# A change to a kernel

A Trainium2 kernel in raw Bass. Each change is traced through the code before it is run; then its result is given, and at the end why.

## The inputs

From the reference program:

~~~python
kernel_name = 'mk_macaron_d1_jaxref_r4_9f8d67'
~~~

The reference program's inputs, by name, type and shape:

~~~text
L0_attn_x: float32 [1, 4096, 256]
L0_attn_Wq: float32 [256, 256]
L0_attn_bq: float32 [256]
L0_attn_Wk: float32 [256, 256]
L0_attn_bk: float32 [256]
L0_attn_Wv: float32 [256, 256]
L0_attn_bv: float32 [256]
L0_attn_Wo: float32 [256, 256]
L0_attn_bo: float32 [256]
L0_ffn_router_weight: float32 [256, 8]
L0_ffn_gate_up_proj: float32 [8, 256, 512]
L0_ffn_gate_up_proj_bias: float32 [8, 512]
L0_ffn_down_proj: float32 [8, 256, 256]
L0_ffn_down_proj_bias: float32 [8, 256]
~~~

## The kernel

This version passes the check below. Parts that the changes do not touch are left out, as marked.

~~~python
from contextlib import ExitStack
import concourse.bass as bass
from concourse import mybir
ALU = mybir.AluOpType
ACT = mybir.ActivationFunctionType
AX = mybir.AxisListType
F32 = mybir.dt.float32
F32R = mybir.dt.float32r
BF16 = mybir.dt.bfloat16
I32 = mybir.dt.int32
U32 = mybir.dt.uint32
P = 128
T, H = 4096, 256
NT = T // P
NG = NT // 2
KC = H // P
E, I = 8, 256
# ... lines 18 to 22 left out
NS = T * TOPK // P + E
NP = NS // 2
FULL = T * TOPK // P + E - 1
RING = 4
# ... lines 27 to 33 left out
MASKED = -3.0e38
SKIP = 16384.0
WEIGHTS_AT = {2: 0, 5: 1, 8: 2, 11: 3, 14: 4}
LOADS_AT = {5: 2, 8: 3, 11: 4, 14: 5}
C_ID, C_UP, C_BLK = 0, P, 2 * P
C_COS = 3 * P
C_SIN = C_COS + NT
C_P = C_SIN + NT * ROT
C_EPS = C_P + 2
C_E = C_EPS + 1
NCONST = C_E + E
NB = H
Q32, Q64 = 32, 64
# ... lines 47 to 52 stand in the diff
def repeat(eng, count, body):
    body(0)
    with eng.Fori(1, count) as it:
        body(it)
def stages(eng, step):
    for g in range(4):
        step(g, g, 0)
    with eng.Fori(1, NG // 4 - 1) as it:
        for j in range(4):
            step(it * 4 + j, j, it)
    for g in range(NG - 4, NG):
        step(g, g % 4, g // 4)
class Steps:
    def __init__(self, eng, sem, passed):
        self.eng, self.sem, self.passed, self.n, self.done_in_body = eng, sem, passed, 0, 0
    def hold(self):
        self.eng.sem_inc(self.passed, 1)
    def mark(self, ins):
        self.n = self.n + 1
        self.done_in_body += 1
        ins.then_inc(self.sem, 1)
        return self.n
    def need(self, n):
        self.eng.wait_ge(self.sem, n)
    def done(self, ins):
        self.need(self.mark(ins))
# ... lines 79 to 98 left out
def build(nc, x, Wq, bq, Wk, bk, Wv, bv, Wo, bo, Wr, Wup, bup, Wdn, bdn, consts, out):
# ... lines 100 to 102 left out
    def sem(name):
        return ctx.enter_context(nc.semaphore(name))
    def scratch(name, shape, dt=F32):
        return nc.dram_tensor(name, shape, dt).ap()
    with ctx:
# ... lines 108 to 119 left out
        xT = [sb(f"xT_{h}", [P, 2, 2, KC, P], F32R) for h in ("hi", "lo")]
# ... lines 121 to 131 left out
        slot_gate = sb("slot_gate", [P, RING, 2], F32)
# ... lines 133 to 140 left out
        ps = ctx.enter_context(nc.psum_tensor("ps", [P, 8, 512], F32))
        ident = cst[:, C_ID:C_ID + P]
        def area(at, *shape, dt=F32):
# ... lines 144 to 146 left out
            words = n // 2 if dt is BF16 else n
            assert at + words <= WORK
            v = work[:, at:at + words]
            if dt is not F32:
# ... lines 151 to 166 left out
        xg = area(0, RING, 2, H + 1)
# ... lines 168 to 170 left out
        ysb = area(4616, RING, 2, H)
# ... lines 172 to 190 left out
        qin = area(3136, 4, 2, H)
        iint = area(6208, 256, dt=I32)
        bstage = area(2304, NB)
        x_loaded = [sem(f"x_loaded{c}") for c in range(4)]
        consts_loaded = sem("consts_loaded")
        router_loaded = sem("router_loaded")
        out_w_loaded = sem("out_w_loaded")
        raw_loaded = [sem(f"raw_loaded{b}") for b in range(2)]
        raw_hi = sem("raw_hi")
        raw_lo = sem("raw_lo")
        folded = sem("folded")
        up_hi = sem("up_hi")
        qk_loaded, qk_folded, qk_hi, qk_lo = sem("qk_loaded"), sem("qk_folded"), sem("qk_hi"), sem("qk_lo")
# ... lines 204 to 210 stand in the diff
        pool_step = sem("pool_step")
        pool_passed = sem("pool_passed")
        dve_passed = sem("dve_passed")
        class Norm:
            def __init__(self, n):
                s = self.s = lambda name: sem(f"{name}{n}")
                self.var, self.sd, self.norm_in, self.xn = s("var"), s("sd"), s("norm_in"), s("xn")
                self.x_T, self.x_hi, self.x_lo = s("x_T"), s("x_hi"), s("x_lo")
        class Layer(Norm):
            def __init__(self, n):
                super().__init__(n)
                s = self.s
# ... lines 223 to 229 left out
                self.hot_used, self.routed = s("hot_used"), s("routed")
                self.ones_in = s("ones_in")
                self.gathered = [s(f"gathered_{k}") for k in range(RING)]
                self.scattered = [s(f"scattered_{k}") for k in range(RING)]
                self.gu, self.glu, self.act = s("gu"), s("glu"), s("act")
                self.a_T, self.a_hi, self.a_lo = s("a_T"), s("a_hi"), s("a_lo")
                self.y_ps, self.y_sb = s("y_ps"), s("y_sb")
                self.y_loaded = [s(f"y_loaded_{j}") for j in range(4 if n else 2)]
                self.y_used = s("y_used")
        L = [Layer(0), Layer(1)]
        A = Norm(2)
        qk_ps, qk_sb, rot_parts, rot_done = sem("qk_ps"), sem("qk_sb"), sem("rot_parts"), sem("rot_done")
        xn_hi, xn_lo, rot_cos = sem("xn_hi"), sem("xn_lo"), sem("rot_cos")
        k_hi, k_lo, g_used = sem("k_hi"), sem("k_lo"), sem("g_used")
        q_stored = [sem("q_stored_a"), sem("q_stored_b")]
        q_loaded = [sem(f"q_loaded_{j}") for j in range(4)]
        mid_pe, mid_dve, m_hi, m_lo = sem("mid_pe"), sem("mid_dve"), sem("m_hi"), sem("m_lo")
        q_T, q_hi, q_lo, o_ps, x_done = sem("q_T"), sem("q_hi"), sem("q_lo"), sem("o_ps"), sem("x_done")
        out_stored = sem("out_stored")
        block = ctx.enter_context(nc.Block())
        x_v = x.rearrange("b (p i) h -> p (b i) h", p=P)
        out_v = out.rearrange("b (p i) h -> p (b i) h", p=P)
        xn_v = [d.rearrange("(p i) h -> p i h", p=P) for d in xn_dram]
# ... lines 253 to 258 stand in the diff
                    area(w, 2, QK, NS * 2, dt=BF16).rearrange("p v k (j r) -> p v k j r", r=2))
        @block.sync
        def _(sp):
            sp.dma_start(cst[:, :], consts).then_inc(consts_loaded, 16)
            def load_x(c):
                sp.dma_start(xs[:, 8 * c:8 * c + 8, :], x_v[:, 8 * c:8 * c + 8, :]).then_inc(x_loaded[c], 16)
            load_x(0)
            load_x(1)
            def load_raw(e, b):
                sp.dma_start(raw[:, b, 0:KC * F].rearrange("p (c f) -> p c f", c=KC),
                             Wup[bass.ds(e, 1)].rearrange("a (c p) f -> p (a c) f", p=P)).then_inc(raw_loaded[b], 16)
                sp.dma_start(first_row[:, b, :], Wup[bass.ds(e, 1), 0:1, :].rearrange("a r f -> (a r) f").to_broadcast(
                    [P, F])).then_inc(raw_loaded[b], 16)
                sp.dma_start(up_bias[:, b, :], bup[bass.ds(e, 1)]).then_inc(raw_loaded[b], 16)
                sp.dma_start(raw[:, b, KC * F:KC * (F + H)].rearrange("p (c f) -> p c f", c=KC),
# ... lines 274 to 276 left out
            load_raw(1, 1)
            load_x(3)
            def load_folded(dst, w, w_bias, loaded):
                sp.dma_start(dst[:, 1, :], w[P:2 * P, :]).then_inc(loaded, 16)
                sp.dma_start(dst[1:P, 0, :], w[1:P, :]).then_inc(loaded, 16)
                sp.dma_start(dst[0:1, 0, :], w_bias.rearrange("(a o) -> a o", a=1)).then_inc(loaded, 16)
            for g in range(NG):
                sp.wait_ge(L[0].xn, g + 1)
                sp.dma_start(pair(xn_v[0], g)[:, :, 0:H - 1], xn_f[g % 4][:, :, 1:H]).then_inc(L[0].xn_stored[g % 4], 16)
                if g in LOADS_AT:
                    sp.wait_ge(raw_lo, LOADS_AT[g] - 1)
                    load_raw(LOADS_AT[g], LOADS_AT[g] % 2)
# ... lines 289 to 295 stand in the diff
            sp.dma_start(first_row[:, 1, 0:H], Wv[0:1, :].to_broadcast([P, H])).then_inc(qk_loaded, 16)
            def wait_scattered(n):
                for k in range(RING):
                    sp.wait_ge(L[n].scattered[k], 16 * sum(halves(s) for s in range(k, NP, RING)))
            wait_scattered(0)
            for b in range(2):
                sp.dma_start(ybuf[:, b], pair(y_v[0], b)).then_inc(L[0].y_loaded[b], 16)
            sp.wait_ge(qk_lo, 1)
            load_folded(wv, Wv, bv, out_w_loaded)
            sp.dma_start(wo, Wo.rearrange("(c p) o -> p c o", p=P)).then_inc(out_w_loaded, 16)
            with sp.Fori(0, NG // 2 - 1) as it:
                for b in range(2):
                    g = it * 2 + b
                    sp.wait_ge(L[0].y_used, g + 1)
                    sp.dma_start(ybuf[:, b], pair(y_v[0], g + 2)).then_inc(L[0].y_loaded[b], 16)
            for b in range(2):
                sp.wait_ge(q_stored[b], 16 * (NG // 2))
            sp.wait_ge(g_used, NG)
            for j in range(4):
                sp.dma_start(qin[:, j], pair(q_dram, j)).then_inc(q_loaded[j], 16)
            with sp.Fori(0, NG // 4 - 1) as it:
                for j in range(4):
                    g = it * 4 + j
                    sp.wait_ge(q_T, g + 1)
                    sp.dma_start(qin[:, j], pair(q_dram, g + 4)).then_inc(q_loaded[j], 16)
            wait_scattered(1)
            for j in range(4):
                sp.dma_start(ybuf[:, j], pair(y_v[1], j)).then_inc(L[1].y_loaded[j], 16)
            def finish(g, j, more):
                sp.wait_ge(L[1].y_used, g + 1)
                if more:
                    sp.dma_start(ybuf[:, j], pair(y_v[1], g + 4)).then_inc(L[1].y_loaded[j], 16)
                sp.dma_start(pair(out_v, g), pair(xs, g)).then_inc(out_stored, 16)
            with sp.Fori(0, NG // 4 - 1) as it:
                for j in range(4):
                    finish(it * 4 + j, j, True)
            for j in range(4):
                finish(NG - 4 + j, j, False)
            sp.wait_ge(out_stored, 16 * NG)
        @block.gpsimd
        def _(pool):
            st = Steps(pool, pool_step, pool_passed)
            pool.dma_start(wr[:, :, :], Wr.rearrange("(c p) e -> p c e", p=P)).then_inc(router_loaded, 16)
            numbers_v = numbers[:, :].rearrange("p (n k) -> p n k", k=2)
            def make_iotas():
                for k, (dst, n, pattern, base) in enumerate((
                        (iotaS, P, [[1, P], [0, 2]], 0),
                        (iotaJ, NS, [[1, NS], [0, 2]], 0),
# ... lines 344 to 350 stand in the diff
                for a in range(KC):
                    for f in range(0, dst.shape[-1], H):
                        ins = nc.gpsimd.tensor_tensor(dst[:, a, f:f + H], src[:, a, f:f + H],
                                                      hi[:, a, f:f + H].bitcast(F32), ALU.subtract)
                return ins
            for e in range(E):
                b = e % 2
                pool.wait_ge(up_hi, 2 * e + 2)
                low(up_w[1][:, :, e, :], raw[:, b, 0:KC * F].rearrange("p (c f) -> p c f", c=KC), up_w[0][:, :, e, :])
                pool.wait_ge(raw_hi, e + 1)
                low(dn_w[1][:, :, e, :], raw[:, b, KC * F:KC * (F + H)].rearrange("p (c f) -> p c f", c=KC),
                    dn_w[0][:, :, e, :]).then_inc(raw_lo, 1)
            def experts(n):
                l = L[n]
                for stored in l.xn_stored:
                    pool.wait_ge(stored, 16 * (NG // len(l.xn_stored)))
                pool.wait_ge(l.gates_stored, 16)
                pool.wait_ge(l.hot_used, NQC)
                nc.gpsimd.memset(xg[:, :, :, 0:1], 1.0).then_inc(l.ones_in, 1)
                pool.wait_ge(l.routed, 1)
                def gather(s):
                    k = s % RING
# ... lines 373 to 383 stand in the diff
                                                oob_is_err=False).then_inc(l.scattered[k], 16)
                for s in range(RING):
# ... lines 386 to 392 stand in the diff
                for s in range(NP - 2, NP):
                    scatter(s)
            experts(0)
            pool.wait_ge(qk_hi, 1)
            low(qk_w[1], qk_raw, qk_w[0]).then_inc(qk_lo, 1)
            def first_pass(g, j, it):
                b = j % 2
                last = isinstance(g, int) and g >= NG - 2
                if not last:
                    v = qk[:, b].rearrange("p u (h j c) -> p u h j c", j=HD // 2, c=2)
                    pool.wait_ge(rot_cos, g + 1)
                    pool.wait_ge(rot_parts, g + 1)
                    r, i = v[:, :, :, 0:ROT, 0], v[:, :, :, 0:ROT, 1]
                    nc.gpsimd.tensor_tensor(r, r, rotr, ALU.subtract)
                    nc.gpsimd.tensor_tensor(i, i, roti, ALU.add).then_inc(rot_done, 1)
                pool.wait_ge(xn_hi, g + 1)
                for u in range(2):
                    ins = nc.gpsimd.tensor_tensor(xn1[1][:, b, u, 0:H], xn_a[:, j, u],
                                                  xn1[0][:, b, u, 0:H].bitcast(F32), ALU.subtract)
                ins.then_inc(xn_lo, 1)
                if not last:
                    pool.wait_ge(k_hi, g + 1)
                    for u in range(2):
                        ins = nc.gpsimd.tensor_tensor(aT[1][:, u].rearrange("p c k -> p (c k)"), qk[:, b, u, H:2 * H],
                                                      aT[0][:, u].rearrange("p c k -> p (c k)").bitcast(F32), ALU.subtract)
# ... lines 418 to 426 left out
        def _(act):
            def bias_row(e, b):
# ... lines 429 to 431 left out
                nc.scalar.activation(into[:, :, 0], rows[:, :, 0], ACT.Copy)
                nc.scalar.activation(into[:, :, 1], rows[:, :, 1], ACT.Copy, bias=1.0).then_inc(bias_in, 1)
            def high_up(e, b, c):
                act.wait_ge(bias_in, e + 1)
                nc.scalar.activation(up_w[0][:, c, e, :], raw[:, b, c * F:(c + 1) * F], ACT.Copy).then_inc(up_hi, 1)
            def high_down(e, b):
                nc.scalar.activation(dn_w[0][:, :, e, :], raw[:, b, KC * F:KC * (F + H)].rearrange("p (c f) -> p c f", c=KC),
                                     ACT.Copy).then_inc(raw_hi, 1)
# ... lines 440 to 465 left out
            def xn_out(l, n, g, b):
                act.wait_ge(l.xn_T, g + 1)
                if n == 1:
                    act.dma_start(pair(xn_v[n], g)[:, :, 0:H - 1], xn_r[:, b, :, 1:H]).then_inc(l.xn_stored[b], 16)
                nc.scalar.activation(xTf[:, b], ps[:, b, :].rearrange("p (u c t) -> p u c t", u=2, c=KC),
                                     ACT.Copy).then_inc(l.xn_Tsb, 1)
            def logits_out(l, g, b):
                act.wait_ge(l.logits, g + 1)
                nc.scalar.activation(pair(logit, g), ps[:, 6 + b, 0:2 * E].rearrange("p (u e) -> p u e", u=2),
                                     ACT.Copy).then_inc(l.logit_sb, 1)
            def norm_step(l, n, g, b, first=False):
                if n == 1 and not (isinstance(g, int) and g == NG - 1):
                    sqrt_var(l, 1 - b, g + 1)
                xn_out(l, n, g, b)
                if not first:
# ... lines 481 to 487 stand in the diff
            for g in range(NG):
                if g % 4 == 1 and g + 3 < NG:
                    span_sqrt(g // 4 + 1)
                if g + 1 < NG:
                    k = (g + 1) % 4
                    wait(act, L[0].xn_stored[k], 16 * ((g + 1) // 4))
                    span_normalise(g + 1)
                norm_step(L[0], 0, g, g % 2, first=g == 0)
                if g in WEIGHTS_AT:
                    e = WEIGHTS_AT[g]
                    bias_row(e, e % 2)
                    for c in range(KC):
# ... lines 500 to 510 left out
            def gates(n):
# ... lines 512 to 519 left out
                for ch in range(NQC):
                    act.wait_ge(l.hot_tile, ch + 1)
                    if ch >= 2:
                        act.wait_ge(l.hot_used, ch - 1)
                    _, ht, values = hot(ch % 2)
                    nc.scalar.activation(values[:, 1], ht, ACT.Copy, scale=cst[:, C_P:C_P + 1]).then_inc(l.hot_hi, 1)
                    if ch == 1:
                        act.wait_ge(l.names_T, 1)
                        nc.scalar.activation(expert[:, :], ps[0:1, 5, 0:NS], ACT.Copy).then_inc(l.names, 1)
                    if n == 0 and ch == 2:
                        bias_row(7, 1)
                    if n == 0 and ch in (3, 4):
                        high_up(7, 1, ch - 3)
# ... lines 533 to 540 stand in the diff
                def a_hi(s, b):
                    act.wait_ge(l.a_T, s + 1)
                    wait(act, l.y_ps, s - 1)
                    n = halves(s)
                    nc.scalar.activation(aTb[b][0][:, 0:n],
                                         ps[:, 6, :].rearrange("p (u c t) -> p u c t", u=2, c=KC)[:, 0:n], ACT.Copy).then_inc(l.a_hi, 1)
                def half_glu(s, b, u):
                    if u == 0:
                        wait(act, l.act, s - 1)
                    act.wait_ge(l.gu, s * 2 + u + 1)
                    nc.scalar.activation(glu[:, b, u, :],
                                         ps[:, 2 + 2 * b + u, :].rearrange("p (f c) -> p f c", c=2)[:, :, 0],
                                         ACT.Gelu_apprx_sigmoid).then_inc(l.glu, 1)
# ... lines 554 to 564 stand in the diff
                        x_hi(s + 1, 1 - b)
                    half_glu(s, b, 0)
                    if halves(s) == 2:
                        half_glu(s, b, 1)
# ... lines 569 to 575 stand in the diff
                def body(it):
                    for d in range(RING):
                        step(it * RING + 1 + d, d, it)
                body(0)
# ... lines 580 to 590 stand in the diff
            nc.scalar.activation(qk_w[0][:, :, :], qk_raw, ACT.Copy).then_inc(qk_hi, 1)
            def xT_high(g, b):
                act.wait_ge(A.x_T, g + 1)
                nc.scalar.activation(xT[0][:, b], ps[:, b, :].rearrange("p (u c t) -> p u c t", u=2, c=KC),
                                     ACT.Copy).then_inc(A.x_hi, 1)
            def qk_out(g, b, k):
                wait(act, q_stored[b], 16 * k)
                wait(act, k_lo, g - 1)
                for u in range(2):
                    act.wait_ge(qk_ps, g * 2 + u + 1)
                    ins = nc.scalar.activation(qk[:, b, u, :], ps[:, 2 + 2 * b + u, :], ACT.Copy)
                ins.then_inc(qk_sb, 1)
            def xn_high(g, j):
                wait(act, g_used, g - 1)
                nc.scalar.activation(xn1[0][:, j % 2, :, 0:H], xn_a[:, j], ACT.Copy).then_inc(xn_hi, 1)
            def scale_cos(g, b):
                act.wait_ge(qk_sb, g + 1)
                for u in range(2):
                    w = qk[:, b, u, :].rearrange("p (h j c) -> p h j c", j=HD // 2, c=2)
                    ins = nc.scalar.activation(w[:, :, 0, :], w[:, :, 0, :], ACT.Copy,
# ... lines 611 to 614 left out
            def k_high(g, b):
                act.wait_ge(rot_done, g + 1)
                wait(act, g_used, g)
                nc.scalar.activation(aT[0].rearrange("p u c k -> p u (c k)"), qk[:, b, :, H:2 * H],
                                     ACT.Copy).then_inc(k_hi, 1)
            def first_pass(g, j, it):
                b, static = j % 2, isinstance(g, int)
                if not (static and g >= NG):
                    wait(act, xn_lo, g - 3)
# ... lines 624 to 640 left out
            def q_high(g, b):
                act.wait_ge(q_T, g + 1)
                nc.scalar.activation(xT[0][:, b], ps[:, 2 + b, :].rearrange("p (u c t) -> p u c t", u=2, c=KC),
                                     ACT.Copy).then_inc(q_hi, 1)
# ... lines 645 to 647 left out
            nc.scalar.activation(qk_w[0][:, :, 0:H], ps[:, 4, :].rearrange("p (a o) -> p a o", a=KC),
                                 ACT.Copy).then_inc(m_hi, 1)
            q_high(2, 0)
            sqrt_var(L[1], 0, 0)
            def second_pass(g, j, it):
                b = j % 2
                static = isinstance(g, int)
# ... lines 655 to 662 left out
        def _(pe):
            def transpose4(bank, src, n=2):
                for u in range(n):
                    for c in range(KC):
                        k = (u * KC + c) * P
                        ins = nc.tensor.transpose(ps[:, bank, k:k + P], src[:, u, c * P:(c + 1) * P], ident)
# ... lines 669 to 679 left out
            def xn_transpose(l, g, j):
                pe.wait_ge(l.xn, g + 1)
                transpose4(j % 2, xn_r[:, j % 2] if l is L[1] else xn_f[j]).then_inc(l.xn_T, 1)
# ... lines 683 to 689 left out
            def layer_norm_loop(l):
                xn_transpose(l, 0, 0)
                def step(g, j, it):
                    if not (isinstance(g, int) and g == NG - 1):
# ... lines 694 to 696 left out
            def route(l):
# ... lines 698 to 703 left out
                for c in range(NQC):
# ... lines 705 to 713 left out
                    if c == 0:
                        pe.wait_ge(l.name_col, 1)
                        nc.tensor.matmul(ps[0:1, 5, 0:P], name_col[:, 0:1], ident, start=True,
                                         stop=True).then_inc(l.names_T, 1)
            def keep_running(count):
                for _ in range(count):
                    nc.tensor.transpose(ps[:, 4, 0:P], ident, ident)
            names = [[pe.alloc_register(f"expert_{k}{u}") for u in range(2)] for k in range(RING)]
            def experts(l):
                keep_running(50)
                pe.wait_ge(l.routed, 1)
                pe.wait_ge(raw_lo, E)
                pe.wait_ge(raw_hi, E)
                pe.wait_ge(l.ones_in, 1)
                def load_names(s, k):
                    pe.load(names[k], expert[0:1, bass.ds(s * 2, 2)])
# ... lines 730 to 740 stand in the diff
                                      up_w[1][:, c, bass.ds(e, 1), :], c == KC - 1, start=c == 0)
                    ins.then_inc(l.gu, 1)
                def a_transpose(s, b):
                    pe.wait_ge(l.act, s + 1)
                    wait(pe, l.a_lo, s)
# ... lines 746 to 754 stand in the diff
                                          dn_w[0][:, c, bass.ds(e[u], 1), :], dn_w[1][:, c, bass.ds(e[u], 1), :],
                                          c == KC - 1)
                    ins.then_inc(l.y_ps, 1)
                def step(s, d, it):
                    b, last = (1 + d) % 2, isinstance(s, int) and s + 1 >= NP
                    if not last:
                        x_transpose(s + 1, 1 - b, (d + 2) % RING, it + (d + 2) // RING)
                    e = named((d + 1) % RING)
                    up(s, b, 0, e[0])
                    if not last:
                        load_names(s + 1, (d + 2) % RING)
                    if halves(s) == 2:
                        up(s, b, 1, e[1])
                    a_transpose(s - 1, 1 - b)
                    if not (isinstance(s, int) and s < 2):
# ... lines 770 to 777 stand in the diff
                up(0, 0, 1, e[1])
                pe.wait_ge(bias_split, 1)
                def body(it):
# ... lines 781 to 791 stand in the diff
            def a_in(g, j):
                pe.wait_ge(A.xn, g + 1)
                transpose4(j % 2, xn_a[:, j]).then_inc(A.x_T, 1)
            def project(g, b):
                for u in range(2):
                    o = ps[:, 2 + 2 * b + u, :]
                    if u == 0:
                        pe.wait_ge(A.x_lo, g + 1)
                    for c in range(KC):
                        ins = product(o, xT[0][:, b, u, c, :], xT[1][:, b, u, c, :], qk_w[0][:, c, :], qk_w[1][:, c, :],
                                      c == KC - 1, start=c == 0)
                    ins.then_inc(qk_ps, 1)
# ... lines 804 to 815 left out
            def first_pass(g, j, it):
                static = isinstance(g, int)
# ... lines 818 to 821 left out
                if static and g == 0:
                    keep_running(12)
                if not (static and g < 3):
                    key_sums(g - 3, (j + 1) % 2, first=static and g == 3, last=static and g == NG + 2)
            keep_running(80)
# ... lines 827 to 847 left out
            def attend(g, b):
                for u in range(2):
                    o = ps[:, 4 + b, u * H:(u + 1) * H]
                    if u == 0:
                        wait(pe, x_done, g - 1)
# ... lines 853 to 855 left out
                    for a in range(KC):
                        ins = product(o, xT[0][:, b, u, a, :], xT[1][:, b, u, a, :], qk_w[0][:, a, 0:H],
# ... lines 858 to 864 left out
            def second_pass(g, j, it):
                b, static = j % 2, isinstance(g, int)
# ... lines 867 to 878 left out
        def _(dve):
# ... lines 880 to 886 left out
            def make_select():
                st.done(v.tensor_tensor(rows, ident[:, 0:E + 1], ident[:, Q32:Q32 + E + 1], ALU.add))
                st.done(v.tensor_tensor(rows, rows, ident[:, Q64:Q64 + E + 1], ALU.add))
                st.done(v.tensor_copy(select[:, :, :], rows[:, :, None].to_broadcast([P, E + 1, P])))
                st.done(v.tensor_scalar(not_first, cst[:, C_P:C_P + 1], 1.0, -1.0, ALU.min, ALU.mult))
            def split_biases():
                dve.wait_ge(bias_loaded, 16 * 6)
                st.done(v.tensor_copy(biases[:, :], bstage))
                st.done(v.tensor_tensor(bstage, bstage, biases[:, :], ALU.subtract))
                for q in (Q32, Q64):
                    st.done(v.tensor_copy(biases[q:q + 32, :], bstage[q:q + 32]))
                st.done(v.tensor_tensor(bstage[Q64:Q64 + 32], bstage[Q64:Q64 + 32], biases[Q64:Q64 + 32, :], ALU.subtract))
                v.tensor_copy(biases[Q64:Q64 + 32, :], bstage[Q64:Q64 + 32]).then_inc(bias_split, 1)
            def fold(e, b, k):
                dve.wait_ge(raw_loaded[b], 64 * (k + 1))
                w = raw[:, b, 0:KC * F].rearrange("p (c f) -> p c f", c=KC)
                v.tensor_tensor(w, w, first_row[:, b, None, :].to_broadcast([P, KC, F]), ALU.subtract).then_inc(folded, 1)
            def fold_rows(w, row):
                v.tensor_tensor(w[:, 1, :], w[:, 1, :], row, ALU.subtract)
# ... lines 906 to 919 left out
            def inverse(l, g, b):
                dve.wait_ge(l.sd, g + 1)
                return st.mark(v.reciprocal(small[:, 12 + 2 * b:14 + 2 * b], small[:, 8 + 2 * b:10 + 2 * b]))
            def normalise(l, dst, g, b, inverted):
                st.need(inverted)
                for u in range(2):
                    ins = v.tensor_scalar(dst[:, u, 0:H], xs[:, bass.ds(g * 2 + u, 1), :].rearrange("p a h -> p (a h)"),
                                          mv[b][u][:, 0:1], small[:, 12 + 2 * b + u:13 + 2 * b + u],
                                          ALU.subtract, ALU.mult)
                ins.then_inc(l.xn, 1)
            def scale_and_shift(l, g, b):
                wait(dve, l.xn, g - 1)
# ... lines 932 to 975 left out
            def span_shifts(c):
                dve.wait_ge(L[0].sd, c + 1)
                wait(dve, L[0].xn, 4 * (c - 1))
# ... lines 979 to 998 left out
            def route(n):
# ... lines 1000 to 1013 left out
                v.tensor_tensor(small[:, 16:16 + NT], top[:, 1, :], top[:, 0, :], ALU.subtract).then_inc(l.gap, 1)
# ... lines 1015 to 1057 left out
                st.done(v.scalar_tensor_tensor(out=nam[:, 1, :], in0=ps[:, 3, NS:2 * NS], scalar=float(NQ // 2),
                                               in1=nam[:, 1, :], op0=ALU.mult, op1=ALU.add))
                st.done(v.tensor_scalar(nam[:, 0, :], nam[:, 1, :], 0.0, SKIP, ALU.is_equal, ALU.mult))
                v.scalar_tensor_tensor(out=sidx[:, :], in0=nam[:, 1, :], scalar=-1.0, in1=nam[:, 0, :],
                                       op0=ALU.add, op1=ALU.add)
                st.done(v.tensor_scalar(gidx[:, :], nam[:, 1, :], -1.0, 0.0, ALU.add, ALU.max))
                st.done(v.tensor_single_scalar(gidx[:, :], gidx[:, :], 1, ALU.logical_shift_right))
                dve.wait_ge(l.names, 1)
                v.engine_nop().then_inc(l.routed, 1)
                st.done(v.tensor_single_scalar(parity[:, :], sidx[:, :], 1, ALU.bitwise_and))
                st.done(v.tensor_copy(second[:, :], parity[:, :]))
                st.done(v.tensor_scalar(sign[:, :], second[:, :], -1.0, 0.5, ALU.mult, ALU.add))
                st.done(v.tensor_scalar(second[:, :], second[:, :], 0.5, None, ALU.mult))
# ... lines 1071 to 1083 stand in the diff
                def a_lo(s, b):
                    dve.wait_ge(l.a_hi, s + 1)
                    n = halves(s)
                    v.tensor_tensor(aTb[b][1][:, 0:n],
                                    ps[:, 6, :].rearrange("p (u c t) -> p u c t", u=2, c=KC)[:, 0:n],
                                    aTb[b][0][:, 0:n].bitcast(F32), ALU.subtract).then_inc(l.a_lo, 1)
                def clip(s, b, u):
                    if u == 0:
                        wait(dve, l.act, s)
                    dve.wait_ge(l.glu, s * 2 + u + 1)
                    return v.tensor_scalar(upv[:, u, :],
                                           ps[:, 2 + 2 * b + u, :].rearrange("p (f c) -> p f c", c=2)[:, :, 1],
                                           1.0 - LIMIT, 1.0 + LIMIT, ALU.max, ALU.min)
                def activate(s, b, between=None):
                    n = halves(s)
                    ins = clip(s, b, 0)
                    if between is not None:
                        between()
                    if n == 2:
                        ins = clip(s, b, 1)
# ... lines 1104 to 1110 stand in the diff
                    if not (isinstance(s, int) and s + 1 >= NP):
                        x_lo(s + 1, 1 - b, (d + 2) % RING)
                    activate(s, b)
                    a_lo(s - 1, 1 - b)
                def body(it):
                    for d in range(RING):
                        step(it * RING + 1 + d, d)
                st.loop((NP - 1) // RING, RING, body)
# ... lines 1119 to 1126 stand in the diff
                def add(c):
                    return v.tensor_tensor(pair(xs, g), pair(xs, g), ybuf[:, j, :, c, :], ALU.add)
                first = st.mark(add(0))
                if between is not None:
                    between()
                st.need(first)
                add(1).then_inc(l.y_used, 1)
            route(0)
            experts(L[0])
            def xT_low(g, b):
                dve.wait_ge(A.x_hi, g + 1)
                v.tensor_tensor(xT[1][:, b], ps[:, b, :].rearrange("p (u c t) -> p u c t", u=2, c=KC),
                                xT[0][:, b].bitcast(F32), ALU.subtract).then_inc(A.x_lo, 1)
            def rotate(g, b):
                dve.wait_ge(qk_sb, g + 1)
                wait(dve, rot_done, g)
# ... lines 1143 to 1147 left out
            def rotate_whole(g, b):
# ... lines 1149 to 1158 left out
                v.tensor_tensor(r, r, rotr, ALU.subtract)
                v.tensor_tensor(i, i, roti, ALU.add).then_inc(rot_done, 1)
            def key_low(g, b):
                dve.wait_ge(k_hi, g + 1)
                v.tensor_tensor(aT[1].rearrange("p u c k -> p u (c k)"), qk[:, b, :, H:2 * H],
                                aT[0].rearrange("p u c k -> p u (c k)").bitcast(F32), ALU.subtract).then_inc(k_lo, 1)
            def first_pass(g, j, it):
                b, static = j % 2, isinstance(g, int)
# ... lines 1167 to 1188 left out
            def q_low(g, b):
                dve.wait_ge(q_hi, g + 1)
                v.tensor_tensor(xT[1][:, b], ps[:, 2 + b, :].rearrange("p (u c t) -> p u c t", u=2, c=KC),
                                xT[0][:, b].bitcast(F32), ALU.subtract).then_inc(q_lo, 1)
# ... lines 1193 to 1200 left out
            v.tensor_tensor(qk_w[1][:, :, 0:H], ps[:, 4, :].rearrange("p (a o) -> p a o", a=KC),
                            qk_w[0][:, :, 0:H].bitcast(F32), ALU.subtract).then_inc(m_lo, 1)
# ... lines 1203 to 1209 left out
            def second_pass(g, j, it):
                b, static = j % 2, isinstance(g, int)
# ... lines 1212 to 1215 left out
                wait(dve, l1.xn_stored[b], 16 * k)
# ... lines 1217 to 1266 left out
~~~

## The check

Each version is built for the chip and then run in the instruction-level simulator with its race detector on. The run must end, and the outputs must be finite and agree with the reference within bounds. A version can fail by a data race, a semaphore race, a deadlock, NaN or inf, wrong values, a read of memory that it has not written, or a refusal by the build. The simulator fills memory that was never written with NaN and refuses most reads of bytes that still belong to an earlier tile. The race detector takes semaphore waits and drains, with what follows from them, as order. Queue order serves between TensorE's matmuls and transposes, except in the row-tile case below; on another engine it does not order a compute instruction's write after an earlier compute instruction's read, whatever the distance. It also counts as data races, when nothing orders them, two engines on one PSUM bank and 32-partition quadrant, reads included; two matmuls from different row tiles of one tiling mode into one bank and quadrant; and two Pool instructions in which different Q7 cores both read or both write the same 16 partitions, the cores being counted from each operand's start partition. A wait on an engine's compute instruction covers its earlier compute instructions. Most reads of SBUF or PSUM bytes last written under another tensor's name are refused, padding included.

## Change 1, to the kernel above

~~~diff
--- before.py
+++ after.py
@@ -47,6 +47,10 @@
 WORK = 8192
 def halves(s):
     return min(2, FULL - 2 * s) if isinstance(s, int) else 2
+def turned(s):
+    return s + 2
+def evicted(s, u):
+    return s + 1 if isinstance(s, int) and s < NP - 3 else NP - 3 + 2 * (s - NP + 3) + u + 1
 def wait(eng, sem, n):
     if not (isinstance(n, int) and n <= 0):
         eng.wait_ge(sem, n)
@@ -204,7 +208,7 @@
         bias_in = sem("bias_in")
         bias_loaded = sem("bias_loaded")
         bias_split = sem("bias_split")
-        bias_zeroed = sem("bias_zeroed")
+        first_tile_in = sem("first_tile_in")
         consts_made = sem("consts_made")
         iotas_made = sem("iotas_made")
         dve_step = sem("dve_step")
@@ -253,6 +257,8 @@
         y_v = [d.rearrange("(p i k) h -> p i k h", p=P, k=TOPK) for d in y_dram]
         def pair(v, g):
             return v[:, bass.ds(g * 2, 2)]
+        def y_bank(s):
+            return {NP - 3: 0, NP - 1: 1}.get(s, 7) if isinstance(s, int) else 7
         def hot(b):
             h, j, w = ((0, 512, 800), (6208, 6720, 1376))[b]
             return (area(h, QK, P, 2, dt=BF16), area(j, QK, NS, 2, dt=BF16),
@@ -289,7 +295,7 @@
             for e in (6, 7):
                 sp.wait_ge(raw_lo, e - 1)
                 load_raw(e, e % 2)
-            sp.wait_ge(L[0].routed, 1)
+            sp.wait_ge(L[0].x_T, turned(RING))
             for w, w_bias, c in ((Wq, bq, 0), (Wk, bk, H)):
                 load_folded(qk_raw[:, :, c:c + H], w, w_bias, qk_loaded)
                 sp.dma_start(first_row[:, 0, c:c + H], w[0:1, :].to_broadcast([P, H])).then_inc(qk_loaded, 16)
@@ -344,7 +350,7 @@
                         (numbers_v, NQ // 2, [[2, NQ // 2], [1, 2]], 1))):
                     st.done(nc.gpsimd.iota(iint[:, 0:n * 2], pattern=pattern, base=base, channel_multiplier=0))
                     st.done(nc.gpsimd.tensor_copy(dst[:, :, :], iint[:, 0:n * 2].rearrange("p (a b) -> p a b", b=2)))
-            nc.gpsimd.memset(bstage, 0.0).then_inc(bias_zeroed, 1)
+            st.mark(nc.gpsimd.memset(bstage, 0.0))
             make_iotas()
             pool.sem_inc(iotas_made, 1)
             def low(dst, src, hi):
@@ -373,11 +379,11 @@
                     for u in range(halves(s)):
                         pool.indirect_dma_start(xg[:, k, u, 1:H + 1], None, xn_dram[n],
                                                 bass.IndirectOffsetOnAxis(ap=gidx[:, 2 * s + u:2 * s + u + 1], axis=0)
-                                                ).then_inc(l.gathered[k], 16)
+                                                ).then_inc(first_tile_in if s == 0 and u == 0 else l.gathered[k], 16)
                 def scatter(s):
                     k = s % RING
-                    pool.wait_ge(l.y_sb, s + 1)
                     for u in range(halves(s)):
+                        pool.wait_ge(l.y_sb, evicted(s, u))
                         pool.indirect_dma_start(y_dram[n],
                                                 bass.IndirectOffsetOnAxis(ap=sidx[:, 2 * s + u:2 * s + u + 1], axis=0),
                                                 ysb[:, k, u, :], None, bounds_check=T * TOPK - 1,
@@ -386,7 +392,7 @@
                     gather(s)
                 for s in range(NP):
                     if s + RING < NP:
-                        pool.wait_ge(l.x_lo, s + 1)
+                        pool.wait_ge(l.x_lo, turned(s))
                         gather(s + RING)
                     if s >= 2:
                         scatter(s - 2)
@@ -481,7 +487,7 @@
                     logits_out(l, g - 1, 1 - b)
             span_sqrt(0)
             span_normalise(0)
-            act.wait_ge(bias_zeroed, 1)
+            act.wait_ge(pool_step, 1)
             for q in (0, Q32, Q64):
                 act.dma_start(bstage[q:q + E, :], bdn).then_inc(bias_loaded, 16)
                 act.dma_start(bstage[q + E:q + E + 1, :], bo.rearrange("(a o) -> a o", a=1)).then_inc(bias_loaded, 16)
@@ -533,8 +539,13 @@
                     if n == 0 and ch == 5:
                         high_down(7, 1)
             def experts(l):
+                def x_hi_tile(b, u):
+                    act.wait_ge(l.x_T, u + 1)
+                    nc.scalar.activation(xT[0][:, b, u],
+                                         ps[:, 5 * u, 0:KC * P].rearrange("p (c t) -> p c t", c=KC),
+                                         ACT.Copy).then_inc(l.x_hi, 1)
                 def x_hi(s, b):
-                    act.wait_ge(l.x_T, s + 1)
+                    act.wait_ge(l.x_T, turned(s))
                     n = halves(s)
                     nc.scalar.activation(xT[0][:, b, 0:n],
                                          ps[:, b, :].rearrange("p (u c t) -> p u c t", u=2, c=KC)[:, 0:n], ACT.Copy).then_inc(l.x_hi, 1)
@@ -554,11 +565,13 @@
                 def y_out(s, k, rounds):
                     act.wait_ge(l.y_ps, s + 1)
                     wait(act, l.scattered[k], 32 * rounds)
-                    act.wait_ge(l.x_lo, s + 1)
+                    act.wait_ge(l.act, s + 1)
+                    late = isinstance(s, int) and s >= NP - 3
                     for u in range(halves(s)):
-                        ins = nc.scalar.activation(ysb[:, k, u, :], ps[:, 7, u * H:(u + 1) * H], ACT.Copy,
+                        ins = nc.scalar.activation(ysb[:, k, u, :], ps[:, y_bank(s), u * H:(u + 1) * H], ACT.Copy,
                                                    scale=slot_gate[:, k, u:u + 1])
-                    ins.then_inc(l.y_sb, 1)
+                        if late or u == 1:
+                            ins.then_inc(l.y_sb, 1)
                 def step(s, d, it):
                     b = (1 + d) % 2
                     if not (isinstance(s, int) and s + 1 >= NP):
@@ -569,7 +582,8 @@
                     a_hi(s - 1, 1 - b)
                     if not (isinstance(s, int) and s < 2):
                         y_out(s - 2, (d + 3) % RING, it - (d == 0))
-                x_hi(0, 0)
+                x_hi_tile(0, 0)
+                x_hi_tile(0, 1)
                 half_glu(0, 0, 0)
                 x_hi(1, 1)
                 half_glu(0, 0, 1)
@@ -580,11 +594,21 @@
                 body(1)
                 with act.Fori(2, (NP - 1) // RING) as it:
                     body(it)
-                for s in range((NP - 1) // RING * RING + 1, NP):
+                for s in range((NP - 1) // RING * RING + 1, NP - 2):
                     step(s, (s - 1) % RING, (s - 1) // RING)
-                y_out(NP - 2, (NP - 2) % RING, (NP - 2) // RING)
+                def y_last(s):
+                    y_out(s, s % RING, s // RING)
+                x_hi(NP - 1, 1)
+                half_glu(NP - 2, 0, 0)
+                a_hi(NP - 3, 1)
+                y_last(NP - 4)
+                half_glu(NP - 2, 0, 1)
+                y_last(NP - 3)
+                a_hi(NP - 2, 0)
+                half_glu(NP - 1, 1, 0)
+                y_last(NP - 2)
                 a_hi(NP - 1, 1)
-                y_out(NP - 1, (NP - 1) % RING, (NP - 1) // RING)
+                y_last(NP - 1)
             gates(0)
             experts(L[0])
             act.wait_ge(qk_folded, 1)
@@ -730,11 +754,21 @@
                 def named(k):
                     return [pe.snap(r, min_val=0, max_val=E - 1) for r in names[k]]
                 def x_transpose(s, b, k, rounds):
-                    pe.wait_ge(l.gathered[k], 32 * rounds + 16 * halves(s))
+                    pe.wait_ge(l.gathered[k], 32 * rounds + 16 * (1 if k == 0 else halves(s)))
                     transpose4(b, xg[:, k], halves(s)).then_inc(l.x_T, 1)
+                def x_transpose_tile(u):
+                    if u == 0:
+                        pe.wait_ge(first_tile_in, 16 * (2 if l is L[1] else 1))
+                    else:
+                        pe.wait_ge(l.gathered[0], 16)
+                    for c in range(KC):
+                        ins = nc.tensor.transpose(ps[:, 5 * u, c * P:(c + 1) * P], xg[:, 0, u, c * P:(c + 1) * P], ident)
+                    ins.then_inc(l.x_T, 1)
                 def up(s, b, u, e):
-                    if u == 0:
-                        pe.wait_ge(l.x_lo, s + 1)
+                    if isinstance(s, int) and s == 0:
+                        pe.wait_ge(l.x_lo, u + 1)
+                    elif u == 0:
+                        pe.wait_ge(l.x_lo, turned(s))
                     o = ps[:, 2 + 2 * b + u, :]
                     for c in range(KC):
                         ins = product(o, xT[0][:, b, u, c, :], xT[1][:, b, u, c, :], up_w[0][:, c, bass.ds(e, 1), :],
@@ -746,9 +780,10 @@
                     transpose4(6, act_v[:, b], halves(s)).then_inc(l.a_T, 1)
                 def down(s, b, e):
                     pe.wait_ge(l.a_lo, s + 1)
-                    wait(pe, l.y_sb, s)
+                    if y_bank(s) == 7:
+                        wait(pe, l.y_sb, min(s, NP - 3) if isinstance(s, int) else s)
                     for u in range(halves(s)):
-                        o = ps[:, 7, u * H:(u + 1) * H]
+                        o = ps[:, y_bank(s), u * H:(u + 1) * H]
                         bias(o, e[u])
                         for c in range(KC):
                             ins = product(o, aTb[b][0][:, u, c, :], aTb[b][1][:, u, c, :],
@@ -770,8 +805,9 @@
                         down(s - 2, b, named((d + 3) % RING))
                 load_names(0, 0)
                 load_names(1, 1)
-                x_transpose(0, 0, 0, 0)
-                keep_running(12)
+                x_transpose_tile(0)
+                keep_running(6)
+                x_transpose_tile(1)
                 e = named(0)
                 up(0, 0, 0, e[0])
                 x_transpose(1, 1, 1, 0)
@@ -781,11 +817,23 @@
                     for d in range(RING):
                         step(it * RING + 1 + d, d, it)
                 repeat(pe, (NP - 1) // RING, body)
-                for s in range((NP - 1) // RING * RING + 1, NP):
+                for s in range((NP - 1) // RING * RING + 1, NP - 2):
                     step(s, (s - 1) % RING, (s - 1) // RING)
-                down(NP - 2, 0, named((NP - 2) % RING))
+                def down_last(s):
+                    down(s, s % 2, named(s % RING))
+                x_transpose(NP - 1, 1, (NP - 1) % RING, (NP - 1) // RING)
+                e = named((NP - 2) % RING)
+                up(NP - 2, 0, 0, e[0])
+                load_names(NP - 1, (NP - 1) % RING)
+                a_transpose(NP - 3, 1)
+                down_last(NP - 4)
+                up(NP - 2, 0, 1, e[1])
+                down_last(NP - 3)
+                a_transpose(NP - 2, 0)
+                up(NP - 1, 1, 0, named((NP - 1) % RING)[0])
+                down_last(NP - 2)
                 a_transpose(NP - 1, 1)
-                down(NP - 1, 1, named((NP - 1) % RING))
+                down_last(NP - 1)
             layer_norm_loop(L[0])
             route(L[0])
             experts(L[0])
@@ -1071,13 +1119,19 @@
                 if n == 0:
                     split_biases()
             def experts(l):
-                def x_lo(s, b, k):
-                    dve.wait_ge(l.x_hi, s + 1)
-                    n = halves(s)
-                    for u in range(n):
+                def gates_in(s, k):
+                    for u in range(halves(s)):
                         v.scalar_tensor_tensor(out=slot_gate[:, k, u:u + 1], in0=xg[:, k, u, H:H + 1],
                                                scalar=sign[:, bass.ds(s * 2 + u, 1)],
                                                in1=second[:, bass.ds(s * 2 + u, 1)], op0=ALU.mult, op1=ALU.add)
+                def x_lo_tile(b, u):
+                    dve.wait_ge(l.x_hi, u + 1)
+                    v.tensor_tensor(xT[1][:, b, u], ps[:, 5 * u, 0:KC * P].rearrange("p (c t) -> p c t", c=KC),
+                                    xT[0][:, b, u].bitcast(F32), ALU.subtract).then_inc(l.x_lo, 1)
+                def x_lo(s, b, k):
+                    dve.wait_ge(l.x_hi, turned(s))
+                    n = halves(s)
+                    gates_in(s, k)
                     v.tensor_tensor(xT[1][:, b, 0:n],
                                     ps[:, b, :].rearrange("p (u c t) -> p u c t", u=2, c=KC)[:, 0:n],
                                     xT[0][:, b, 0:n].bitcast(F32), ALU.subtract).then_inc(l.x_lo, 1)
@@ -1104,7 +1158,10 @@
                     st.done(ins)
                     v.scalar_tensor_tensor(out=act_v[:, b, 0:n], in0=glu[:, b, 0:n], scalar=GLU_LIMIT,
                                            in1=upv[:, 0:n, :], op0=ALU.min, op1=ALU.mult).then_inc(l.act, 1)
-                x_lo(0, 0, 0)
+                x_lo_tile(0, 0)
+                dve.wait_ge(l.x_hi, 2)
+                gates_in(0, 0)
+                x_lo_tile(0, 1)
                 activate(0, 0, lambda: x_lo(1, 1, 1))
                 def step(s, d):
                     b = (1 + d) % 2
@@ -1119,8 +1176,12 @@
                 if l is L[0]:
                     dve.wait_ge(qk_loaded, 16 * 9)
                     fold_rows(qk_raw, first_row[:, 0, :]).then_inc(qk_folded, 1)
-                for s in range((NP - 1) // RING * RING + 1, NP):
+                for s in range((NP - 1) // RING * RING + 1, NP - 2):
                     step(s, (s - 1) % RING)
+                x_lo(NP - 1, 1, (NP - 1) % RING)
+                activate(NP - 2, 0, lambda: a_lo(NP - 3, 1))
+                a_lo(NP - 2, 0)
+                activate(NP - 1, 1)
                 a_lo(NP - 1, 1)
             def combine(l, g, j, k, between=None):
                 dve.wait_ge(l.y_loaded[j], 16 * (k + 1))
~~~

### Trace

1. The diff, in order.
 - `turned(s)` = s+2 and `evicted(s, u)` are added; semaphore `bias_zeroed` goes and `first_tile_in` comes.
 - `y_bank` gives bank 0 for NP-3, 1 for NP-1, else 7.
 - SP's qk load waits on `L[0].x_T` instead of `routed`.
 - Pool: the memset of `bstage` marks `pool_step`, and ACT waits `pool_step` 1. The first gather signals `first_tile_in`; scatter waits per half; the gather refill waits `x_lo` at `turned(s)`.
 - ACT: `x_hi_tile` on banks 0 and 5; `y_out` waits `l.act`, uses `y_bank`, and signals per half when late; a new tail.
 - PE: `x_transpose_tile`, new `up`/`down` waits, a new tail.
 - DVE: `gates_in`, `x_lo_tile`, a new tail.

2. Constants. `E`, `FULL` and `NS` with two outputs per token (`y_v` uses TOPK, ybuf has c in 0 and 1) give NS = 72, NP = 36, FULL = 71. So `halves(35)` = 1 and all others are 2. The loops cover s = 1..32, `step(33)` follows, and 34 and 35 are written out.

3. `pool_step`. `st.mark(memset)` makes it 1, and the iotas and copies then take 2 to 7. Can ACT's wait of 1 be met by an iota whose memset is unfinished? A wait on an engine's compute instruction covers its earlier compute instructions, so a later value also implies the memset. The Steps loop method is left out; any later clear on Pool would come after Pool's `up_hi` waits, which need ACT to have passed this one for experts whose copies follow it. `bias_loaded` remains 6 × 16.

4. SP's new wait is `x_T` ≥ 6. PE's transpose of s = 4 is the sixth increment (two tiles, then s = 1, 2, 3, 4). PE passed `l.routed` before any of them, so the order is stronger than before. Can the delay deadlock? DVE needs `qk_loaded` only after its loop to s = 32, and nothing up to x_T = 6 needs it. Closed.

5. First tile semaphores. In layer 0 the s = 0, u = 0 gather takes `first_tile_in` to 16, in layer 1 to 32; PE waits 16 and 32. `gathered[0]` gets 16 from s = 0, u = 1, then 48 after s = 4: PE waits `32 * 1 + 16 * 1` = 48. At s = 32, rounds 8, it waits 272 = 16 + 8·32. For k = 3, s = 35, 256 + 16 = 272, one half. Could s = 4 gathers fill the wait of 16? Pool issues them after `x_lo` ≥ 2, which follows tile 1's transpose.

6. xg slot reuse. Gather 4 overwrites `xg[:, 0]`, whose gate column is read by `gates_in(0, 0)`. That read stands before `x_lo_tile(0, 1)` on DVE, whose increment makes `x_lo` 2, so the read is covered. `gates_in` waits `x_hi` ≥ 2, reached through x_T 2, which needs both gathers; the bytes are written.

7. Bank 5 as a landing place. The latest earlier users: the `names_T` matmul and ACT's read of `ps[0:1, 5, 0:NS]`. ACT's read signals `names`, DVE waits `names` then signals `routed`, PE waits `routed`. Next writer is `up(1, 1, 1)`, after `x_lo` ≥ 3 at u = 0, behind ACT's and DVE's reads of tile 1. While PE writes bank 5, ACT may read bank 0: different banks. `keep_running` writes bank 4, untouched by either.

8. Counts of x. Tile 0 gives x_T, x_hi and x_lo 1, tile 1 gives 2, s = 1 gives 3 = `turned(1)`, s = 35 gives 37. `up(0, 0, 0)` waits 1 and `up(0, 0, 1)` waits 2, matching the halves of xT read. `x_transpose(2)` into bank 0 is queued after `up(0,0,0)`, whose wait shows bank 0 read by both engines.

9. slot_gate. `y_out(s)` now waits `act` ≥ s+1 instead of x_lo. `gates_in(s)` precedes `activate(s)` on DVE in every form: s = 0 at the start, s = 1 in `between`, s = 35 before `activate(34)`. So the gates are visible. Overwrite by `gates_in(s+4)` waits `x_hi` for s+4, and ACT issues that in step s+3, after `y_out(s)` in step s+2. For 35, `y_out(31)` is in step 33, ahead of `x_hi(35, 1)`. Closed.

10. `y_sb` counts. s = 0..32 give 1..33; s = 33 gives 34 and 35; 34 gives 36 and 37; 35 gives 38. `evicted(33, 0)` = 33+0+0+1 = 34, `evicted(34, 1)` = 37, `evicted(35, 0)` = 38. `down(34)` waits `min(34, 33)` = 33, that is `y_out(32)` done with bank 7; `down(32)` waits 32. Both are right.

11. Banks 0 and 1 in the tail. `down(33)` writes the whole of bank 0. Its last readers are `x_hi(34)` and `x_lo(34)`; `up(34, 0, 0)` earlier waited `x_lo` ≥ 36. `down(35)` writes bank 1 after `up(35)` waited 37. Could the next writers race ACT's reads? `a_in(0)` waits `A.xn`, which follows combine, `y_loaded`, every scatter and thus every `y_sb`. The Trainium skill's page on PSUM says a start clears bits, not data, across the bank; each half's group is finished before the other starts, just as in bank 7.

12. Tail progress. PE: x_transpose 35, up 34/0, a_transpose 33 (act 34, a_lo 33: from step 33), down 32, up 34/1, down 33 (a_lo 34), a_transpose 34 (act 35), up 35, down 34 (a_lo 35), a_transpose 35, down 35.
 - ACT's glu 69 then a_hi 33 needs a_T 34: present. y 32 needs y_ps 33, with down 32 needing only a_lo 33. glu 70 follows up 34/1.
 - DVE's `activate(34)` takes glu 69, a_lo 33, then glu 70, giving act 35.
 - ACT's y 33 needs y_ps 34 and `scattered[1]` 256, from scatter 29, which waits only y_sb 30. Then a_hi 34, DVE a_lo 34, glu 71 from up 35, y 34, act 36, a_hi 35, a_lo 36, y 35. No cycle appears.

13. Buffers in the tail. `up(34)` on banks 2 and 3 and `up(35)` on bank 4 follow act 33 and act 34 in earlier a_transposes. `aTb[1]` for a_hi 33 waits y_ps 32; `aTb[0]` for a_hi 34 waits 33; for 35 it waits 34: each the down that read it. act_v[:, 0] is rewritten after a_lo 33, past a_transpose 32. Registers: names[3] reloads for 35 after down 31 used them; names[0..2] stay until down 32, 33 and 34.

14. Scatter halves. Scatter of (33, 0) may read ysb[:, 1, 0] while ACT writes ysb[:, 1, 1]: disjoint bytes. `wait_scattered` totals are unchanged.

15. No fault was found. The riskiest new access is `down(33)` into bank 0, closed by `up`'s `pe.wait_ge(l.x_lo, turned(s))` for s = 34. The hidden Steps loop and route lines are the remaining doubt; the forecast is a pass.

Verdict before the run: it passes the check (chance of passing: 86 in 100).

### Result

The version passed the check. It also gave the right result on a Trainium2 chip.

## Why change 1 passed

A near version failed with a semaphore race:

~~~text
SemaphoreRace: PE (I-3409) waits for semaphore $156 gathered_00 >= 16, which can be met by Pool (I-440) (incremented it to 16) and also by Pool (I-443) (incremented it to 32): on hardware the wait may pass after either.
~~~

From that version to this one (the hunks that bear on the fault; 5 others are left out):

~~~diff
--- before.py
+++ after.py
@@ -209,5 +209,5 @@
         bias_loaded = sem("bias_loaded")
         bias_split = sem("bias_split")
-        bias_zeroed = sem("bias_zeroed")
+        first_tile_in = sem("first_tile_in")
         consts_made = sem("consts_made")
         iotas_made = sem("iotas_made")
@@ -380,5 +380,5 @@
                         pool.indirect_dma_start(xg[:, k, u, 1:H + 1], None, xn_dram[n],
                                                 bass.IndirectOffsetOnAxis(ap=gidx[:, 2 * s + u:2 * s + u + 1], axis=0)
-                                                ).then_inc(l.gathered[k], 16)
+                                                ).then_inc(first_tile_in if s == 0 and u == 0 else l.gathered[k], 16)
                 def scatter(s):
                     k = s % RING
@@ -755,11 +755,13 @@
                     return [pe.snap(r, min_val=0, max_val=E - 1) for r in names[k]]
                 def x_transpose(s, b, k, rounds):
-                    pe.wait_ge(l.gathered[k], 32 * rounds + 16 * halves(s))
+                    pe.wait_ge(l.gathered[k], 32 * rounds + 16 * (1 if k == 0 else halves(s)))
                     transpose4(b, xg[:, k], halves(s)).then_inc(l.x_T, 1)
                 def x_transpose_tile(u):
-                    pe.wait_ge(l.gathered[0], 16 * (u + 1))
+                    if u == 0:
+                        pe.wait_ge(first_tile_in, 16 * (2 if l is L[1] else 1))
+                    else:
+                        pe.wait_ge(l.gathered[0], 16)
                     for c in range(KC):
-                        k = (u * KC + c) * P
-                        ins = nc.tensor.transpose(ps[:, 0, k:k + P], xg[:, 0, u, c * P:(c + 1) * P], ident)
+                        ins = nc.tensor.transpose(ps[:, 5 * u, c * P:(c + 1) * P], xg[:, 0, u, c * P:(c + 1) * P], ident)
                     ins.then_inc(l.x_T, 1)
                 def up(s, b, u, e):
~~~

The riskiest place is PE's early start on half of pair 0. Two indirect gathers fill `xg[:, 0]` and can be in flight together. In the near version both increment `gathered[0]`, and PE waits `16 * (u + 1)`. The message names that fault: PE's wait for `gathered_00 >= 16` can be met by Pool I-440 or I-443, by their counts of 16 and 32 the u = 0 and u = 1 gathers of pair 0, so 16 does not say which tile has landed. The message gives the rule; the Trainium skill's DMA page warns likewise that two DMAs in flight on one semaphore can fill each other's count.

Here `first_tile_in if s == 0 and u == 0 else l.gathered[k]` gives each of these two gathers its own semaphore. `first_tile_in` holds 16, then 32 in layer 1, one gather per layer. `gathered[0]` reaches 16 from u = 1 alone. The s = 4 gathers wait `x_lo` ≥ 2, which follows PE's transpose of tile 1, so they cannot fill that wait. From then on PE waits for every outstanding increment: 32·1 + 16 = 48 at s = 4, and 32·8 + 16 = 272 at s = 32.

`pool_step` ≥ 1 replaces `bias_zeroed`: `st.mark(nc.gpsimd.memset(bstage, 0.0))` is the first mark.

The trace in hindsight. Step 5 decided it: it counted both semaphores and asked whether the s = 4 gathers could fill the wait of 16.

Step 12 is false where it says "with down 32 needing only a_lo 33". `down` also waits `y_sb`, here 32 (`min(32, 33)`), as step 10 itself says. It is met by `y_out(31)`, earlier on ACT, so no cycle follows.

Step 2 infers TOPK = 2, and step 3's remark on clears concerns the unprinted loop method. Steps 7 and 11 lean on left-out route and combine lines. The pass settles these doubts for the simulator, and the correct chip run agrees.

To carry over. When a change lets a consumer start after the first of two DMAs in flight, check that each partial wait has a semaphore the other DMA cannot increment, and that the slot's next gathers are held until that wait has passed or the increments it counts have been made.
